# A change to a kernel

A Trainium2 kernel in raw Bass. Each change is traced through the code before it is run; then its result is given, and at the end why.

## The inputs

From the reference program:

~~~python
kernel_name = 'mk_prb_d1_jaxref_r8_12c2d6'
~~~

The reference program's inputs, by name, type and shape:

~~~text
L0_attn_hidden_states: float32 [4, 512, 512]
L0_attn_Wq: float32 [4096, 512]
L0_attn_Wk: float32 [1024, 512]
L0_attn_Wv: float32 [1024, 512]
L0_attn_Wo: float32 [512, 4096]
L0_attn_Wg: float32 [4096, 512]
L0_attn_Win: float32 [32, 512]
L0_attn_dt_bias: float32 [32]
L0_attn_A_log_bias: float32 [32]
L0_attn_gnorm_w: float32 [128]
L0_ffn_router_w: float32 [512, 16]
L0_ffn_router_b: float32 [16]
L0_ffn_router_bias: float32 [16]
L0_ffn_ew1: float32 [16, 512, 128]
L0_ffn_eb1: float32 [16, 128]
L0_ffn_ew2: float32 [16, 512, 128]
L0_ffn_eb2: float32 [16, 128]
L0_ffn_ew3: float32 [16, 128, 512]
L0_ffn_eb3: float32 [16, 512]
L0_ffn_sw1: float32 [512, 256]
L0_ffn_sb1: float32 [256]
L0_ffn_sw2: float32 [512, 256]
L0_ffn_sb2: float32 [256]
L0_ffn_sw3: float32 [256, 512]
L0_ffn_sb3: float32 [512]
~~~

## The kernel

This version passes the check below. Parts that the changes do not touch are left out, as marked.

~~~python
from contextlib import ExitStack
import numpy as np
import concourse.bass as bass
from concourse import mybir
F32 = mybir.dt.float32
F32R = mybir.dt.float32r
I32 = mybir.dt.int32
ALU = mybir.AluOpType
ACT = mybir.ActivationFunctionType
AX = mybir.AxisListType
P = 128
HID = 512
KC = HID // P
H, KV, D = 32, 8, 128
HG = H // KV
B, L = 4, 512
NCH = L // P
HALVES = 2
ROWS = B // HALVES
NT = ROWS * NCH
NTA = HALVES * NT
TOK = NT * P
E, GROUPS = 16, 4
EG = E // GROUPS
PICKS = 2
MT = NTA * PICKS + E
# ... lines 27 to 37 left out
RT = E + E * E + MT
def build(nc, x, order, wq, wg, wkv, wo, wlog, dtb, alog, gnw, rb, rbias, ws1, wm, brow, b1, b2, rtab, cos, sin,
          gdram, xnd, xts, coefd, rld, bdram, slotmap, part, osd, out):
    ctx = ExitStack()
    with ctx:
        place = {}
        def sb(name, shape, dt=F32):
            t = ctx.enter_context(nc.sbuf_tensor(name, shape, dt))
            place[name] = (nc.sbuf_base - 4 * int(np.prod(shape[1:])), shape)
            return t
        def as_f32(name):
            offset, shape = place[name]
# ... lines 50 to 57 stand in the diff
        dt = coef[:, 1]
        wdec = coef[:, 2]
        cdec = coef[:, 3]
        hcoef = sb("hcoef", [P, ROWS, 4, NCH, HG])
        slots = sb("slots", [P, NTA * PICKS], I32)
        gates = sb("gates", [P, NTA * PICKS])
        tokid = sb("tokid", [P, NTA], I32)
        sidx = sb("sidx", [P, 2 * PICKS], I32)
# ... lines 66 to 73 stand in the diff
        wol = sb("wol", [P, HG, 512], F32R)
        wkvh = sb("wkvh", [P, KC, 256], F32R)
        wkvl = sb("wkvl", [P, KC, 256], F32R)
        stage = sb("stage", [P, 2, 512])
        qh = sb("qh", [P, HG, 512], F32R)
        ql = sb("ql", [P, HG, 512], F32R)
        kh = sb("kh", [P, 512], F32R)
        kl = sb("kl", [P, 512], F32R)
        knh = sb("knh", [P, 3, P], F32R)
        knl = sb("knl", [P, 3, P], F32R)
        vh = sb("vh", [P, 512], F32R)
        vl = sb("vl", [P, 512], F32R)
        vf = sb("vf", [P, 512])
# ... lines 87 to 94 stand in the diff
        gbc = sb("gbc", [P, 2, 512])
        gm = sb("gm", [P, 2, 512])
        wfh = sb("wfh", [P, 512], F32R)
# ... lines 98 to 100 left out
        stl = sb("stl", [P, 512], F32R)
# ... lines 102 to 109 left out
        onesr = sb("onesr", [P, P], F32R)
# ... lines 111 to 120 left out
        rmseps = sb("rmseps", [P, 1])
        one = sb("one", [P, 1])
        def flat(t):
# ... lines 124 to 130 stand in the diff
        wlh = wgfh[:, 0:KC * LW].rearrange("p (k n) -> p k n", k=KC)
        wll = wgfl[:, 0:KC * LW].rearrange("p (k n) -> p k n", k=KC)
        wlraw = rflat[:, 0:KC * LW].rearrange("p (k n) -> p k n", k=KC)
        brraw = gmflat[0:E + 1, 0:768]
        brh, brl = wgfh[0:E + 1, 1024:1792], wgfl[0:E + 1, 1024:1792]
        bst = zhf[:, 0:6 * NTA].rearrange("p (t n) -> p t n", t=NTA)
        mv = zhf[:, 128:128 + 2 * NTA].rearrange("p (t n) -> p t n", t=NTA)
# ... lines 138 to 149 left out
        def xt_parts(t):
            if t < NT:
                ts = slice(t * P, (t + 1) * P)
# ... lines 153 to 157 left out
        m12 = gflat[:, 768:1280].rearrange("p (k t n) -> p k t n", k=PICKS, t=NTA)
# ... lines 159 to 163 left out
        limits, below, tileno = rtb[:, 0:E], rtb[:, E:E + E * E], rtb[:, E + E * E:RT]
        qflat, lflat = flat(qhf), flat(qlf)
        def ranks(i):
            return qflat[:, i * 256:(i + 1) * 256].rearrange("p (t n) -> p t n", t=NTA)
        before_t = [ranks(0), ranks(1)]
# ... lines 169 to 185 stand in the diff
        w3h = [woh[:, j, :] for j in range(2)]
        w3l = [wol[:, j, :] for j in range(2)]
# ... lines 188 to 193 left out
        mgs = [gmflat[:, 256 + j * P:256 + (j + 1) * P] for j in range(2)]
        mht = [gmflat[:, 512 + j * P:512 + (j + 1) * P] for j in range(2)]
# ... lines 196 to 212 stand in the diff
        per_step = dict(
            proj=10, tr=2, score=4, cstate=3, yinter=3, yintra=4, ssq=4, oproj=4,
            vraw=1, ropehi=5, vhi=1, knhi=1, dec=4, expg=3, vwhi=3, whi=4, sthi=3, tanh=4, ysq=4, ssqc=4,
            rsln=1, rms=1, zhi=4,
            coef=1, roperd=5, rope=5, q3lo=1, knlo=1, wsc=4, wlo=4, vwlo=3, stt=3, stlo=3, yt=3, y=4, gated=4, u=4, z=4, accd=4,
            ropelo=4, vlo=1, gmask=4, zlo=4,
# ... lines 219 to 245 left out
        xn_out = [sem(f"xn_out{j}") for j in range(4)]
# ... lines 247 to 261 left out
        b3_in = sem("b3_in")
# ... lines 263 to 273 left out
        slots_made = sem("slots_made")
# ... lines 275 to 277 left out
        u_up = sem("u_up")
        u_act = sem("u_act")
        u_silu = sem("u_silu")
        u_mul = sem("u_mul")
        u_hi = sem("u_hi")
# ... lines 283 to 289 stand in the diff
        m12_hi = sem("m12_hi")
        m12_lo = sem("m12_lo")
# ... lines 292 to 295 left out
        mx_lo = sem("mx_lo")
# ... lines 297 to 299 left out
        m_h = sem("m_h")
        m_ht = sem("m_ht")
        mh_hi = sem("mh_hi")
# ... lines 303 to 312 stand in the diff
        def value(name, s, half, k):
            n = per_step[name]
# ... lines 315 to 317 left out
        class At:
            def __init__(self, eng, s, half):
                self.eng, self.s, self.half = eng, s, half
            def wait(self, name, k):
                self.put(S[name], value(name, self.s, self.half, k))
            def before(self, name, k):
                self.put(S[name], value(name, self.s, self.half, k - per_step[name]))
            def put(self, semaphore, count):
                if self.eng is nc.sync:
                    hold(self.eng, semaphore, count)
# ... lines 328 to 331 left out
        def hold(eng, semaphore, count):
            eng.wait_ge(semaphore, count)
            eng.sem_inc(passed, 1)
# ... lines 335 to 339 left out
        def u_count(half, f):
            return half * 4 + f + 1
        def shared_base(half):
            return piece_base(half) + 6 + 14 * KV
        def z_lo(pool, at, c, hi=zh, lo=zl):
            at.wait("zhi", c + 1)
            nc.gpsimd.tensor_tensor(lo[:], yb[:, c, :], hi[:].bitcast(F32), ALU.subtract).then_inc(S["zlo"], 1)
        block = ctx.enter_context(nc.Block())
        @block.sync
        def _(sp):
# ... lines 350 to 352 left out
            sp.sem_inc(m12_lo, 2)
# ... lines 354 to 359 left out
            for j in range(XQ):
                if j < 4:
                    sp.dma_start(acc[:, 2 * j:2 * j + 2, :], xv[:, 2 * j:2 * j + 2, :]).then_inc(x_in[j], 16)
                else:
                    sp.dma_start((gate, yb)[j - 4][:], xv[:, 4 * j - 8:4 * j - 4, :]).then_inc(x_in[j], 16)
# ... lines 365 to 371 left out
            for t in range(NTA + 1):
                if t > NT:
                    hold(sp, xt_lo, t)
                    for k in range(2):
                        hi_lo = (qh, ql)[k]
                        sp.dma_start(xts[k, :, t - 1 - NT, :], plain(hi_lo[:, (t - 1) % 4, :])).then_inc(
                            xts_out[(t - 1) % 4], 16)
                if t < NTA:
                    hold(sp, xt_made, t + 1)
                    sp.dma_start(xnd[t], xring[t % 4]).then_inc(xn_out[t % 4], 16)
# ... lines 382 to 395 left out
            def attention(half):
                with sp.Fori(0, KV) as kv:
                    kvn = (kv + 1) % KV
                    for b in range(ROWS):
                        s = half * STEPS + kv * ROWS + b
                        at = At(sp, s, half)
                        def gload(c):
# ... lines 403 to 412 left out
                            sp.dma_start(gbc[:, c % 2, :].rearrange("p (h i) -> p h i", h=HG), src).then_inc(
# ... lines 414 to 416 left out
                        def row(w, k, j):
# ... lines 418 to 447 left out
            def shared_bias(half):
                hold(sp, br_out, 48)
                At(sp, half * STEPS + STEPS, half).wait("oproj", 4)
                sp.dma_start(plain(b3s), bdram[E, :, 256:768]).then_inc(b3_in, 16)
# ... lines 452 to 459 left out
            sp.dma_start(rtb, rtab.partition_broadcast(P)).then_inc(rt_in, 16)
            for blk in range(2):
# ... lines 462 to 464 left out
                for k in range(2):
                    src = xts[k, :, blk * NCH:(blk + 1) * NCH, :].rearrange("p t (k n) -> p k t n", k=KC)
                    for kc in range(KC):
                        dst = plain((xnh, xnl)[k][:, kc, blk * L:(blk + 1) * L])
                        sp.dma_start(dst.rearrange("p (t n) -> p t n", t=NCH), src[:, kc]).then_inc(xn_in[blk], 16)
# ... lines 470 to 473 left out
            hold(sp, u_add, 8)
            sp.dma_start(part.rearrange("t p n -> p t n"), acc[:]).then_inc(part_out, 16)
            hold(sp, part_out, 16)
            sp.dma_start(acc[:], xv[:, NT:NTA, :]).then_inc(x1_in, 16)
            attention(1)
            shared_pieces(1)
# ... lines 480 to 519 stand in the diff
            made = [0]
            def link(ins):
                made[0] += 1
                ins.then_inc(const_made, 1)
                pool.wait_ge(const_made, made[0])
# ... lines 525 to 539 left out
            def split_lo(half, n, hi_out, lo_out):
                pool.wait_ge(wsplit_hi, piece_base(half) + n[0] + 1)
                g.tensor_tensor(lo_out, stage[:, n[1], 0:lo_out.shape[-1]], hi_out.bitcast(F32), ALU.subtract).then_inc(wsplit_lo, 1)
            for t in range(NTA):
                if t % NT == 0:
                    pool.wait_ge(ln_rstd, t // NT + 1)
                if t >= 4:
                    pool.wait_ge(xn_out[t % 4], 16 * (t // 4))
                    pool.wait_ge(xt_tr, t - 3)
                g.tensor_scalar(xring[t % 4], xtile(t), mv[:, t, 0:1], rstd[:, t:t + 1], ALU.subtract,
                                ALU.mult).then_inc(xt_made, 1)
# ... lines 551 to 558 left out
            for j in range(4):
                pool.wait_ge(xn_out[j], 16 * 4)
# ... lines 561 to 564 left out
            def attention(half):
                with pool.Fori(0, KV) as kv:
                    for b in range(ROWS):
# ... lines 568 to 571 left out
                        def gmasked(c):
# ... lines 573 to 577 left out
                            g.tensor_tensor(gm[:, c % 2, :].rearrange("p (h i) -> p h i", h=HG),
                                            gbc[:, c % 2, :].rearrange("p (h i) -> p h i", h=HG),
                                            amask[:].unsqueeze(1).broadcast_to([P, HG, P]),
                                            ALU.add).then_inc(S["gmask"], 1)
                        def rope_lo(i, hi, lo):
                            at.wait("ropehi", i + 1)
                            g.tensor_tensor(lo, t2[:, (5 * b + i) % 2, :], hi.bitcast(F32),
                                            ALU.subtract).then_inc(S["ropelo"], 1)
# ... lines 586 to 595 left out
                        g.tensor_tensor(vl[:], vf[:], vh[:].bitcast(F32), ALU.subtract).then_inc(S["vlo"], 1)
# ... lines 597 to 606 left out
                        for c in range(NCH - 1):
# ... lines 608 to 618 left out
                            elif half == 1 and c == 0:
                                g.tensor_copy(sidx[:], slots[:, bass.ds(kv * 4, 4)]).then_inc(sc_copied, 1)
                                g.tensor_copy(stok[:], tokid[:, bass.ds(kv * 2, 2)]).then_inc(sc_copied, 1)
# ... lines 622 to 626 left out
            def flush(half):
# ... lines 628 to 634 left out
                at.wait("zlo", 4)
            def h_lo(half, f):
                pool.wait_ge(u_hi, u_count(half, f))
                g.tensor_tensor(HL[f], gm[:, f % 2, :], HH[f].bitcast(F32), ALU.subtract).then_inc(u_lo, 1)
# ... lines 639 to 641 left out
            g.memset(yb[:], 0.0).then_inc(cleared, 1)
# ... lines 643 to 648 left out
            pool.wait_ge(slots_made, 1)
            attention(1)
            flush(1)
            def gather_x(k):
                if k >= 4:
                    pool.wait_ge(mx_tr, k - 3)
                g.indirect_dma_start(xraw[k % 4], None, xnd.rearrange("t p n -> (t p) n"),
                                     bass.IndirectOffsetOnAxis(ap=idxt[:, k:k + 1], axis=0)).then_inc(mx_in[k % 4], 16)
            pool.wait_ge(idx_in, 16)
            pool.wait_ge(u_up, u_count(1, 0))
# ... lines 659 to 666 stand in the diff
                if t >= 4:
                    pool.wait_ge(cb, t - 3)
                for k in range(PICKS):
                    r = (PICKS * t + k) % 8
                    g.indirect_dma_start(picked[r], None, osd.rearrange("p i n -> (p i) n"),
# ... lines 672 to 686 stand in the diff
            a = nc.scalar
            def split_hi(half, n, hi_out):
                act.wait_ge(stg[n[1]], ((piece_base(half) + n[0] - n[1]) // 2 + 1) * 16)
                a.activation(hi_out, stage[:, n[1], 0:hi_out.shape[-1]], ACT.Copy).then_inc(wsplit_hi, 1)
# ... lines 691 to 698 left out
            a.activation(gn[:], gn[:], ACT.Copy, scale=0.5).then_inc(aseq, 1)
            a.activation(b1t[:], b1t[:], ACT.Copy, scale=0.5).then_inc(aseq, 1)
# ... lines 701 to 703 left out
            a.activation(wlh, wlraw, ACT.Copy).then_inc(wl_hi, 1)
            for r in range(HALVES):
                act.wait_ge(ln_stats, r + 1)
                ts = slice(r * NT, (r + 1) * NT)
                a.activation(rstd[:, ts], mv[:, ts, 1], ACT.Sqrt, bias=lneps[:, 0:1]).then_inc(ln_std, 1)
                for t in range(r * NT, (r + 1) * NT):
# ... lines 710 to 712 left out
                    a.activation(xt_parts(t)[0], PJ[t % 2][:].rearrange("p (k n) -> p k n", k=KC),
                                 ACT.Copy).then_inc(xt_hi, 1)
# ... lines 715 to 717 left out
            a.activation(brh, brraw, ACT.Copy).then_inc(br_hi, 1)
# ... lines 719 to 730 left out
            def rms_batch(at, half):
                at.before("ssqc", 4)
                a.activation(rs[:], rs[:], ACT.Ln, scale=1.0 / D, bias=rmseps[:, 0:1]).then_inc(S["rsln"], 1)
                at.wait("rsln", 1)
                a.activation(rs[:], rs[:], ACT.Exp, scale=-0.5).then_inc(S["rms"], 1)
            def z_hi(at, c, hi=zh):
# ... lines 737 to 741 left out
                a.activation(hi[:], yb[:, c, :], ACT.Copy).then_inc(S["zhi"], 1)
            def attention(half):
                with act.Fori(0, KV) as kv:
                    for b in range(ROWS):
# ... lines 746 to 751 left out
                        def rope_hi(i, hi):
                            at.wait("rope", i + 1)
                            a.activation(hi, t2[:, (5 * b + i) % 2, :], ACT.Copy).then_inc(S["ropehi"], 1)
# ... lines 755 to 808 left out
                        for c in range(NCH):
# ... lines 810 to 812 left out
                            a.activation(wfh[:], gm[:, c % 2, :], ACT.Copy).then_inc(S["whi"], 1)
                            if c < 3:
# ... lines 815 to 822 left out
                                a.activation(sth[:], st[:], ACT.Copy).then_inc(S["sthi"], 1)
# ... lines 824 to 828 left out
                            if c:
                                at.wait("ssq", c)
                                a.activation(rs[:, c - 1, :], TR[:], ACT.Copy).then_inc(S["ssqc"], 1)
                            at.wait("y", c + 1)
                            a.activation(y2[:], yb[:, c, :], ACT.Square).then_inc(S["ysq"], 1)
                        at.wait("ssq", 4)
                        a.activation(rs[:, 3, :], TR[:], ACT.Copy).then_inc(S["ssqc"], 1)
# ... lines 836 to 845 left out
            def h_act(half, f):
                act.wait_ge(u_up, u_count(half, f))
                if f >= 2:
                    act.wait_ge(u_mul, u_count(half, f - 2))
                    act.wait_ge(u_lo, u_count(half, f - 2))
                bias = b1t[:, f % 2:f % 2 + 1]
                a.activation(t2[:, f % 2, :], UP[f % 2][0][:], ACT.Identity, scale=0.5, bias=bias)
                a.activation(gm[:, f % 2, :], UP[f % 2][0][:], ACT.Tanh, scale=0.5, bias=bias).then_inc(u_act, 1)
            def h_hi(half, f):
                act.wait_ge(u_mul, u_count(half, f))
                a.activation(HH[f], gm[:, f % 2, :], ACT.Copy).then_inc(u_hi, 1)
# ... lines 857 to 864 left out
            for f in (2, 3):
                h_act(0, f)
                h_hi(0, f)
            act.wait_ge(u_down, NT)
            for j in range(4):
                split_hi(1, (2 + j, j % 2), wqh[:, j, :])
# ... lines 871 to 883 stand in the diff
            def x_hi(k):
                act.wait_ge(mx_tr, k + 1)
                a.activation(mxh[k % 2], MX[k % 2][:].rearrange("p (k n) -> p k n", k=KC), ACT.Copy).then_inc(mx_hi, 1)
            def evict(i):
                act.wait_ge(m_dn, i + 1 + 4)
                if i >= 4:
                    act.wait_ge(mo_out[i % 4], mo_from + 16 * (i // 4))
                a.activation(mo[i % 4], MO[i % 2][:], ACT.Copy).then_inc(m_ev, 1)
# ... lines 892 to 905 stand in the diff
                a.activation(mth[i % 2], MU[i % 2][:, 0:P], ACT.Tanh, scale=0.5).then_inc(m_tanh, 1)
                if i + 2 < MT:
                    x_hi(i + 2)
                act.wait_ge(m_ht, i + 1)
                a.activation(mhh[i % 4], MH[:, 0:P], ACT.Copy, scale=0.5).then_inc(mh_hi, 1)
                if i + 2 < MT:
# ... lines 912 to 914 left out
                if i + 1 < MT:
                    w3_hi(i + 1)
                if i:
# ... lines 918 to 926 stand in the diff
                nc.tensor.matmul(out_, a_hi, b_hi, start=first, stop=False)
                nc.tensor.matmul(out_, a_hi, b_lo, start=False, stop=False)
                return nc.tensor.matmul(out_, a_lo, b_hi, start=False, stop=last)
# ... lines 930 to 960 left out
            def out_proj(at, c, heads=range(HG), hi=zh, lo=zl, bank=OU):
                if heads[0] == 0:
                    at.wait("zlo", c + 1)
# ... lines 964 to 972 left out
            def attention(half):
                with pe.Fori(0, KV) as kv:
                    for b in range(ROWS):
                        s = half * STEPS + kv * ROWS + b
                        at = At(pe, s, half)
                        rows = slice(b * L, (b + 1) * L)
                        if half == 1:
                            pe.wait_ge(xn_in[b], 16 * 2 * KC)
                        def weights(n):
                            pe.wait_ge(wsplit_lo, piece_base(half) + kv * 14 + 6 + n + 2)
# ... lines 983 to 1061 left out
                        if half == 1:
                            pe.wait_ge(u_add, NT)
# ... lines 1064 to 1103 left out
            def shared_up(half, f):
                blk, j = f // 2, f % 2
                rows = slice(blk * L, (blk + 1) * L)
                for i, bank in enumerate(UP[f % 2]):
                    for k in range(KC):
                        ws = slice(i * 512 + k * P, i * 512 + (k + 1) * P)
                        ins = mm3(bank[:], FW[j][0][:, ws], FW[j][1][:, ws], xnh[:, k, rows], xnl[:, k, rows], k == 0,
                                  k == KC - 1)
                ins.then_inc(u_up, 1)
            def first_ups(half):
                at = At(pe, half * STEPS + STEPS, half)
                pe.wait_ge(wsplit_lo, shared_base(half) + 2)
                at.before("gated", 4)
                shared_up(half, 0)
                pe.wait_ge(wsplit_lo, shared_base(half) + 4 + 2)
# ... lines 1119 to 1134 stand in the diff
            for f in (2, 3):
                pe.wait_ge(u_mul, u_count(0, f - 2))
                shared_up(0, f)
            at = At(pe, STEPS, 0)
            at.wait("accd", 4)
            pe.wait_ge(b3_in, 16)
            shared_down(0, 0)
            pe.wait_ge(u_mul, u_count(0, 2))
# ... lines 1143 to 1145 left out
            nc.tensor.matmul(PJ[1][:, 0:NTA * E], ones[:], mflat, start=True, stop=True).then_inc(rk_done, 1)
# ... lines 1147 to 1151 left out
            def turn_x(k):
                pe.wait_ge(mx_in[k % 4], 16 * (k // 4 + 1))
                if k >= 2:
                    pe.wait_ge(mx_lo, k - 1)
# ... lines 1156 to 1159 left out
            def expert_up(i):
                pe.wait_ge(mx_lo, i + 1)
                pe.wait_ge(m12_lo, i + 1 + 2)
                pe.wait_ge(mb_in[i % 4], 32 * (i // 4 + 1))
                if i >= 2:
                    pe.wait_ge(m_h, i - 1)
# ... lines 1166 to 1170 left out
                nc.tensor.matmul(bank, onesr[0:2, :], mb12[i % 4], start=False, stop=True).then_inc(m_up, 1)
            def turn_h(i):
                pe.wait_ge(m_h, i + 1)
                if i:
                    pe.wait_ge(mh_lo, i)
                nc.tensor.transpose(MH[:, 0:P], mht[i % 2], ident[:]).then_inc(m_ht, 1)
            def expert_down(i):
                pe.wait_ge(mh_lo, i + 1)
                pe.wait_ge(m3_lo, i + 1 + 2)
                if i >= 2:
                    pe.wait_ge(m_ev, i - 1)
# ... lines 1182 to 1210 stand in the diff
            n = [0]
            dve.wait_ge(const_made, CONSTS)
            dve.wait_ge(const_in, 16 * CONST_DMAS)
            def link(ins):
                n[0] += 1
                ins.then_inc(dseq, 1)
                dve.wait_ge(dseq, n[0])
# ... lines 1218 to 1222 left out
            def aggregate(r):
# ... lines 1224 to 1227 left out
                ts = slice(r * NT, (r + 1) * NT)
                v.reciprocal(rstd[:, ts], rstd[:, ts]).then_inc(ln_rstd, 1)
            def low_parts(t):
# ... lines 1231 to 1234 left out
                v.tensor_tensor(lo, PJ[t % 2][:].rearrange("p (k n) -> p k n", k=KC), plain(hi),
                                ALU.subtract).then_inc(xt_lo, 1)
# ... lines 1237 to 1241 left out
            v.tensor_tensor(wll, wlraw, plain(wlh), ALU.subtract).then_inc(wl_lo, 1)
# ... lines 1243 to 1251 left out
            v.tensor_tensor(brl, brraw, plain(brh), ALU.subtract).then_inc(br_lo, 1)
# ... lines 1253 to 1267 left out
            v.tensor_scalar(dd, uu, 1.0, None, ALU.subtract).then_inc(to_act, 1)
# ... lines 1269 to 1278 left out
            v.tensor_tensor(gg, gg, bc(nA[:], [P, NTA, H], 1), ALU.mult).then_inc(g_made, 1)
# ... lines 1280 to 1302 left out
            def attention(half):
                with dve.Fori(0, KV) as kv:
                    for b in range(ROWS):
# ... lines 1306 to 1364 left out
                        v.tensor_tensor(ql[:, 3, :], t2[:, (5 * b + 4) % 2, :], qh[:, 3, :].bitcast(F32),
                                        ALU.subtract).then_inc(S["q3lo"], 1)
                        at.wait("knhi", 1)
                        v.tensor_tensor(knl[:], TR[:, 0:3 * P].rearrange("p (a b) -> p a b", a=3),
                                        knh[:].bitcast(F32), ALU.subtract).then_inc(S["knlo"], 1)
# ... lines 1370 to 1372 left out
                        for c in range(NCH):
# ... lines 1374 to 1376 left out
                            v.tensor_tensor(wfl[:], gm[:, c % 2, :], wfh[:].bitcast(F32),
                                            ALU.subtract).then_inc(S["wlo"], 1)
# ... lines 1379 to 1396 left out
                            if c:
                                at.wait("yinter", c)
                                at.wait("expg", c)
                                v.tensor_tensor(yb[:, c, :], YE[:], yb[:, c, :], ALU.mult).then_inc(S["yt"], 1)
                            if c < 3:
                                at.wait("sthi", c + 1)
                                v.tensor_tensor(stl[:], st[:], sth[:].bitcast(F32), ALU.subtract).then_inc(
                                    S["stlo"], 1)
                            at.wait("yintra", c + 1)
                            if c:
                                at.wait("yt", c)
                                v.tensor_tensor(yb[:, c, :], YI[:], yb[:, c, :], ALU.add).then_inc(S["y"], 1)
                            else:
                                at.wait("zlo", 1)
                                v.tensor_copy(yb[:, 0, :], YI[:]).then_inc(S["y"], 1)
# ... lines 1412 to 1414 left out
                        for c in range(NCH):
# ... lines 1416 to 1421 left out
                            v.tensor_tensor(yv, yv, gate[:, :, c * P:(c + 1) * P], ALU.mult).then_inc(S["u"], 1)
# ... lines 1423 to 1426 left out
            def flush_acc(half):
                at = At(dve, half * STEPS + STEPS, half)
                for c in range(NCH):
                    late_acc(at, c, 1, TOU[c])
            def h_mul(half, f):
                gv = gm[:, f % 2, :]
                dve.wait_ge(u_act, u_count(half, f))
                v.scalar_tensor_tensor(gv, gv, 1.0, t2[:, f % 2, :], ALU.add, ALU.mult).then_inc(u_silu, 1)
# ... lines 1435 to 1445 stand in the diff
                for i, pick in enumerate((first, second)):
                    link(v.tensor_reduce(mx1[:, :, 0], left, AX.X, ALU.max))
                    link(v.tensor_tensor(work, left, mx1.broadcast_to(shape), ALU.is_equal))
                    link(v.tensor_tensor(work, work, bc(orderb[:, 0:m], shape, 1), ALU.mult))
                    link(v.tensor_reduce(mx1[:, :, 0], work, AX.X, ALU.max))
                    link(v.tensor_tensor(pick, work, mx1.broadcast_to(shape), ALU.is_equal))
# ... lines 1452 to 1454 left out
            def route_scores():
                dve.wait_ge(rt_in, 32)
                link(v.tensor_reduce(mx1[:, :, 0], rlg, AX.X, ALU.max))
                v.tensor_tensor(sm, rlg, mx1.broadcast_to([P, NTA, E]), ALU.subtract).then_inc(rsoft, 1)
# ... lines 1459 to 1471 left out
            def route_experts():
                best_two(m1, m2, mk, E, sm, rk)
                v.tensor_tensor(msum, m1, m2, ALU.add).then_inc(rk_made, 1)
            def summed(out_, in_):
                link(v.tensor_reduce(out_, in_, AX.X, ALU.add))
            def over_picks(t):
                return t.unsqueeze(1).broadcast_to([P, PICKS, NTA, E])
            def route_slots():
# ... lines 1480 to 1482 left out
                v.tensor_tensor(pos, inclusive, msum, ALU.subtract).then_inc(rk_read, 1)
# ... lines 1484 to 1492 left out
                link(v.tensor_tensor(cmp_e, count.unsqueeze(2).broadcast_to([P, E, E]),
                                     limits.unsqueeze(1).broadcast_to([P, E, E]), ALU.is_gt))
                summed(ntl, cmp_e)
                link(v.tensor_tensor(cmp_e, ntl.unsqueeze(1).broadcast_to([P, E, E]),
                                     below.rearrange("p (e k) -> p e k", e=E), ALU.mult))
                summed(base_e, cmp_e)
# ... lines 1499 to 1523 stand in the diff
            route_scores()
            h_mul(0, 1)
            route_groups()
            flush_acc(0)
            h_mul(0, 2)
# ... lines 1529 to 1532 left out
            add_shared(0, 1)
            dve.wait_ge(cf_in, 16)
            dve.wait_ge(cleared, 2)
            attention(1)
            flush_z(1)
# ... lines 1538 to 1543 stand in the diff
                                ALU.subtract).then_inc(mx_lo, 1)
# ... lines 1545 to 1560 stand in the diff
                dve.wait_ge(m_gs, i + 1)
                if i >= 2:
                    dve.wait_ge(m_ht, i - 1)
                v.tensor_tensor(mht[i % 2], mgs[i % 2], MU[i % 2][:, P:2 * P], ALU.mult).then_inc(m_h, 1)
                if i + 2 < MT:
                    x_low(i + 2)
                dve.wait_ge(mh_hi, i + 1)
                v.scalar_tensor_tensor(mhl[i % 4], MH[:, 0:P], 0.5, plain(mhh[i % 4]), ALU.mult,
                                       ALU.subtract).then_inc(mh_lo, 1)
                if i + 2 < MT:
# ... lines 1571 to 1580 stand in the diff
                dve.wait_ge(pk_in[t % 4], pk_from + 32 * (t // 4 + 1))
                for k in range(PICKS):
                    r = (PICKS * t + k) % 8
                    if k:
# ... lines 1585 to 1601 stand in the diff
    import concourse.bacc as bacc
    from concourse.bass_utils import run_bass_kernel_spmd
    a = {k: np.asarray(w) for k, w in inputs.items()}
# ... lines 1605 to 1611 left out
    def up(ws):
        w = ws.reshape(HID, 2, P).transpose(1, 0, 2)
        return w.reshape(2, KC, P, P).transpose(0, 2, 1, 3).reshape(2, P, HID)
    shared = np.concatenate([up(ffn["sw1"]), up(ffn["sw2"]), ffn["sw3"].reshape(2, P, HID)], axis=2)
    slice0 = np.concatenate([shared[0], np.zeros((P, HID), np.float32)], axis=1).reshape(1, P, KC, 512).transpose(0, 2, 1, 3)
    w12 = np.concatenate([ffn["ew1"], ffn["ew2"]], axis=2).reshape(E, KC, P, 2 * P).transpose(0, 2, 1, 3)
    wm = np.concatenate([w12.reshape(E, P, KC * 2 * P), ffn["ew3"]], axis=2)
    brow = np.concatenate([
# ... lines 1620 to 1626 stand in the diff
        wg=by_group(att["Wg"], HG * D),
        wkv=np.concatenate([by_group(att["Wk"], D), by_group(att["Wv"], D)], axis=3)
        .reshape(KV, 2, 2, P, 2 * D).transpose(0, 1, 3, 2, 4).reshape(KV, 2, P, 4 * D),
        wo=att["Wo"].reshape(HID, KV, HG, D).transpose(1, 2, 3, 0),
        wlog=np.concatenate([att["Win"].T, ffn["router_w"]], axis=1).reshape(KC, P, LW).transpose(1, 0, 2),
        dtb=att["dt_bias"], alog=att["A_log_bias"], gnw=att["gnorm_w"].reshape(D, 1),
# ... lines 1633 to 1659 left out
~~~

## The check

Each version is built for the chip and then run in the instruction-level simulator with its race detector on. The run must end, and the outputs must be finite and agree with the reference within bounds. A version can fail by a data race, a semaphore race, a deadlock, NaN or inf, wrong values, a read of memory that it has not written, or a refusal by the build. The simulator fills memory that was never written with NaN and refuses most reads of bytes that still belong to an earlier tile.

## Change 1, to the kernel above

~~~diff
--- before.py
+++ after.py
@@ -50,8 +50,13 @@
             return nc.alloc_sbuf_tensor_at(name + "_f32", shape, F32, offset=offset)
         def pb(name):
             return ctx.enter_context(nc.psum_tensor(name, [P, 512], F32))
+        gate = sb("gate", [P, HG, 512])
+        yb = sb("yb", [P, NCH, 512])
         xnh = sb("xnh", [P, KC, TOK], F32R)
         xnl = sb("xnl", [P, KC, TOK], F32R)
+        wqh = sb("wqh", [P, KC, 512], F32R)
+        wql = sb("wql", [P, KC, 512], F32R)
+        experts = nc.alloc_sbuf_tensor_at("experts", [P, E, 1024], F32, offset=place["gate"][0])
         acc = sb("acc", [P, NT, HID])
         coef = sb("coef", [P, 4, NT, H])
         negG = coef[:, 0]
@@ -66,8 +71,6 @@
         stok = sb("stok", [P, 2], I32)
         idxt = sb("idxt", [P, MT], I32)
         etab = sb("etab", [1, MT], I32)
-        wqh = sb("wqh", [P, KC, 512], F32R)
-        wql = sb("wql", [P, KC, 512], F32R)
         wgh = sb("wgh", [P, KC, 512], F32R)
         wgl = sb("wgl", [P, KC, 512], F32R)
         woh = sb("woh", [P, HG, 512], F32R)
@@ -87,8 +90,6 @@
         t1 = sb("t1", [P, 512])
         t2 = sb("t2", [P, 2, 512])
         y2 = sb("y2", [P, 512])
-        gate = sb("gate", [P, HG, 512])
-        yb = sb("yb", [P, NCH, 512])
         rs = sb("rs", [P, NCH, 512])
         zh = sb("zh", [P, 512], F32R)
         zl = sb("zl", [P, 512], F32R)
@@ -124,7 +125,8 @@
             return t[:].rearrange("p a b -> p (a b)")
         def plain(t):
             return t.bitcast(F32)
-        khf, klf, vhf, vlf, zhf, qhf, qlf = [as_f32(name) for name in ("kh", "kl", "vh", "vl", "zh", "qh", "ql")]
+        khf, klf, vhf, vlf, zhf, qhf, qlf, wghf, wglf = [
+            as_f32(name) for name in ("kh", "kl", "vh", "vl", "zh", "qh", "ql", "wgh", "wgl")]
         gflat, rflat, yflat, gmflat = flat(gate), flat(rs), flat(yb), flat(gm)
         wgfh, wgfl, wqfh, wqfl = flat(wgh), flat(wgl), flat(wqh), flat(wql)
         xring = [t2[:, 0, :], t2[:, 1, :], gbc[:, 0, :], gbc[:, 1, :]]
@@ -169,17 +171,17 @@
         tot, pos = ranks(2), ranks(3)
         cmp_e = qflat[:, 1024:1280].rearrange("p (e k) -> p e k", e=E)
         ntl, base_e, end_e = [qflat[:, 1280 + i * 16:1296 + i * 16] for i in range(3)]
-        rr, bb = [qflat[:, 1344 + i * 32:1376 + i * 32].rearrange("p (k t) -> p k t", k=PICKS) for i in range(2)]
-        ri = qflat[:, 1408:1440].bitcast(I32)
-        rq = qflat[:, 1440:1472]
+        rr, bb, ee_ = [qflat[:, 1344 + i * 32:1376 + i * 32].rearrange("p (k t) -> p k t", k=PICKS)
+                       for i in range(3)]
+        ri = qflat[:, 1440:1472].bitcast(I32)
+        rq = qflat[:, 1472:1504]
         prod = y2[:].rearrange("p (k t n) -> p k t n", k=PICKS, t=NTA)
-        cmp_t = lflat[0:1, 0:MT * (E - 1)].rearrange("p (i e) -> p i e", i=MT)
-        ef = lflat[0:1, 768:768 + MT]
+        cmp_t = lflat[0:1, 0:(MT - E) * (E - 1)].rearrange("p (i e) -> p i e", i=MT - E)
+        ef = lflat[0:1, 768:768 + MT - E]
         HH = [kh[:], vh[:], zh[:], wfh[:]]
         HL = [kl[:], vl[:], zl[:], wfl[:]]
         FW = [(wqfh, wqfl), (wgfh, wgfl)]
         b3s = sth[0:2, :]
-        raw12 = [gflat[:, j * 1024:(j + 1) * 1024] for j in range(2)]
         raw3 = [gbc[:, j, :] for j in range(2)]
         w12h = [flat(qh)[:, j * 1024:(j + 1) * 1024] for j in range(2)]
         w12l = [flat(ql)[:, j * 1024:(j + 1) * 1024] for j in range(2)]
@@ -196,17 +198,17 @@
         mhh = [vwh[:, j * P:(j + 1) * P] for j in range(4)]
         mhl = [vwl[:, j * P:(j + 1) * P] for j in range(4)]
         mo = [rs[:, j, :] for j in range(4)]
-        mb12 = [t[0:2, o:o + 256] for t in (zh, zl) for o in (0, 256)]
+        mb12 = [stl[0:2, 0:256], stl[0:2, 256:512], flat(knh)[0:2, 0:256], flat(knl)[0:2, 0:256]]
         mb3 = [t[0:2, j, :] for t in (woh, wol) for j in (2, 3)]
         picked = [gate[:, j, :] for j in range(4)] + [qhf[:, j, :] for j in range(4)]
-        partb = [yb[:, j, :] for j in range(4)]
+        partb = [t[:, j, :] for t in (wghf, wglf) for j in range(4)]
         PJ = [pb("PJ0"), pb("PJ1")]
         SC, TR, YI, YE, CS, OU = [pb(n) for n in ("SC", "TR", "YI", "YE", "CS", "OU")]
         LG = [SC, YI]
         TZ = [(zh, zl), (wfh, wfl), (vwh, vwl), (sth, stl)]
         TOU = [OU, YE, YI, SC]
         UP = [(PJ[0], PJ[1]), (TR, CS)]
-        DN = [OU, YE, YI, SC]
+        DN = [[OU, YE, YI, SC], [YI] * NCH]
         MX, MU, MH, MO = [PJ[0], PJ[1]], [TR, CS], SC, [OU, YE]
         def sem(name):
             return ctx.enter_context(nc.semaphore(name))
@@ -283,7 +285,7 @@
         u_lo = sem("u_lo")
         u_down = sem("u_down")
         u_add = sem("u_add")
-        m12_in = [sem("m12_in0"), sem("m12_in1")]
+        m12_in = [sem(f"m12_in{j}") for j in range(4)]
         m3_in = [sem("m3_in0"), sem("m3_in1")]
         mb_in = [sem(f"mb_in{j}") for j in range(4)]
         mx_in = [sem(f"mx_in{j}") for j in range(4)]
@@ -303,10 +305,9 @@
         mh_lo = sem("mh_lo")
         m_dn = sem("m_dn")
         m_ev = sem("m_ev")
-        part_in, part_from = xn_out, 16 * 4
+        part_in = sem("part_in")
         mo_out, mo_from = xts_out, 32 * 2
         pk_in, pk_from = mx_in, 16 * (MT // 4)
-        part_free = [sem(f"part_free{j}") for j in range(4)]
         cb_one = sem("cb_one")
         cb = sem("cb")
         out_done = sem("out_done")
@@ -480,40 +481,52 @@
             at = At(sp, 2 * STEPS, 1)
             hold(sp, sc_out, 16 * 4 * KV)
             sp.dma_start(idxt[:], slotmap.rearrange("(p i) o -> p (i o)", p=P)).then_inc(idx_in, 16)
-            at.before("u", 4)
-            at.before("expg", 3)
-            at.before("gmask", 4)
-            def weights(k, par, four):
-                e = sp.value_load(etab[0:1, bass.ds(k, 1)], min_val=0, max_val=E - 1)
-                row = wm[bass.ds(e, 1), :, :].rearrange("o p n -> (o p) n")
-                hold(sp, m12_lo, k + 1)
-                sp.dma_start(raw12[par], row[:, 0:1024]).then_inc(m12_in[par], 16)
+            def load_up(e):
+                sp.dma_start(experts[:, e, :], wm[e, :, 0:1024]).then_inc(m12_in[e % 4], 16)
+            def load_down(row, k, par):
                 hold(sp, m3_lo, k + 1)
                 sp.dma_start(raw3[par], row[:, 1024:1536]).then_inc(m3_in[par], 16)
-                bias = bdram[bass.ds(e, 1), :, :].rearrange("o r n -> (o r) n")
+            def load_bias(bias, k, four):
                 hold(sp, m_dn, k + 1)
                 sp.dma_start(plain(mb12[four]), bias[:, 0:256]).then_inc(mb_in[four], 16)
                 sp.dma_start(plain(mb3[four]), bias[:, 256:768]).then_inc(mb_in[four], 16)
+            at.before("u", 4)
+            load_up(0)
+            load_up(1)
+            at.before("expg", 3)
+            at.before("gmask", 4)
+            for e in range(2):
+                load_down(wm[e], e, e)
+            at.wait("zlo", 4)
+            load_up(2)
+            load_up(3)
+            shared_bias(1)
+            for e in range(2):
+                load_bias(bdram[e], e, e)
+            hold(sp, u_up, u_count(1, 3))
+            for e in range(2, E):
+                load_down(wm[e], e, e % 2)
+                load_bias(bdram[e], e, e % 4)
+                if e + 2 < E:
+                    if e + 2 == E - 4:
+                        hold(sp, u_down, 2 * NT)
+                    load_up(e + 2)
             hold(sp, slots_made, 1)
-            at.wait("zlo", 4)
-            shared_bias(1)
-            with sp.Fori(0, MT // 4) as q:
+            with sp.Fori(E // 4, MT // 4) as q:
                 for j in range(4):
-                    weights(q * 4 + j, j % 2, j)
-            for t in range(4):
-                sp.dma_start(partb[t], part[t]).then_inc(part_in[t], 16)
+                    k = q * 4 + j
+                    e = sp.value_load(etab[0:1, bass.ds(k, 1)], min_val=0, max_val=E - 1)
+                    load_down(wm[bass.ds(e, 1), :, :].rearrange("o p n -> (o p) n"), k, j % 2)
+                    load_bias(bdram[bass.ds(e, 1), :, :].rearrange("o r n -> (o r) n"), k, j)
+            for t in range(NT):
+                sp.dma_start(partb[t], part[t]).then_inc(part_in, 16)
             for t in range(NT):
                 hold(sp, cb, t + 1)
-                sp.dma_start(out[0, t], partb[t % 4]).then_inc(part_free[t % 4], 16)
-                if t < 4:
-                    hold(sp, part_free[t], 16)
-                    sp.dma_start(partb[t], part[t + 4]).then_inc(part_in[t], 16)
+                sp.dma_start(out[0, t], partb[t]).then_inc(out_done, 16)
             for t in range(NT):
                 hold(sp, cb, NT + t + 1)
                 sp.dma_start(out[1, t], acc[:, t, :]).then_inc(out_done, 16)
-            for done in part_free:
-                sp.wait_ge(done, 32)
-            sp.wait_ge(out_done, 16 * NT)
+            sp.wait_ge(out_done, 16 * NTA)
         @block.gpsimd
         def _(pool):
             g = nc.gpsimd
@@ -659,8 +672,8 @@
             At(pool, 2 * STEPS, 1).before("u", 4)
             for k in range(4):
                 gather_x(k)
-            h_lo(1, 0)
-            h_lo(1, 1)
+            for f in range(4):
+                h_lo(1, f)
             for k in range(4, MT):
                 gather_x(k)
             def gather_picked(t):
@@ -672,15 +685,10 @@
                                          bass.IndirectOffsetOnAxis(ap=slots[:, PICKS * t + k:PICKS * t + k + 1],
                                                                    axis=0)).then_inc(pk_in[t % 4], 16)
             pool.wait_ge(m_up, MT)
+            pool.wait_ge(m12_lo, MT + 2)
             for j in range(4):
                 pool.wait_ge(mo_out[j], mo_from + 16 * (MT // 4))
-            for t in range(4):
-                gather_picked(t)
-            h_lo(1, 2)
-            for t in range(4, 7):
-                gather_picked(t)
-            h_lo(1, 3)
-            for t in range(7, NTA):
+            for t in range(NTA):
                 gather_picked(t)
         @block.scalar
         def _(act):
@@ -871,13 +879,17 @@
             act.wait_ge(cleared, 2)
             attention(1)
             flush(1)
-            h_act(1, 0)
-            h_hi(1, 0)
-            h_act(1, 1)
-            h_hi(1, 1)
+            later = {}
+            def load_number(k):
+                later[k] = act.value_load(etab[0:1, k:k + 1], min_val=0, max_val=E - 1)
             def w12_hi(k):
-                act.wait_ge(m12_in[k % 2], 16 * (k // 2 + 1))
-                a.activation(w12h[k % 2], raw12[k % 2], ACT.Copy).then_inc(m12_hi, 1)
+                if k < E:
+                    act.wait_ge(m12_in[k % 4], 16 * (k // 4 + 1))
+                    raw = experts[:, k, :]
+                else:
+                    raw = experts[:, bass.ds(later[k], 1), :].rearrange("p o n -> p (o n)")
+                act.wait_ge(m12_lo, k + 1)
+                a.activation(w12h[k % 2], raw, ACT.Copy).then_inc(m12_hi, 1)
             def w3_hi(k):
                 act.wait_ge(m3_in[k % 2], 16 * (k // 2 + 1))
                 a.activation(w3h[k % 2], raw3[k % 2], ACT.Copy).then_inc(m3_hi, 1)
@@ -892,14 +904,25 @@
             def store(i):
                 act.wait_ge(m_ev, i + 1)
                 act.dma_start(osd[:, i, :], mo[i % 4]).then_inc(mo_out[i % 4], 16)
+            h_act(1, 0)
+            h_hi(1, 0)
+            h_act(1, 1)
+            h_hi(1, 1)
             w12_hi(0)
+            h_act(1, 2)
+            h_hi(1, 2)
             w12_hi(1)
+            h_act(1, 3)
+            h_hi(1, 3)
             x_hi(0)
             x_hi(1)
             At(act, 2 * STEPS, 1).wait("oproj", 4)
             w3_hi(0)
-            act.wait_ge(u_lo, u_count(1, 1))
+            act.wait_ge(u_lo, u_count(1, 3))
+            act.wait_ge(slots_made, 1)
             for i in range(MT):
+                if E <= i + 3 < MT:
+                    load_number(i + 3)
                 act.wait_ge(m_up, i + 1)
                 if i >= 2:
                     act.wait_ge(m_gs, i - 1)
@@ -918,9 +941,6 @@
                     store(i - 1)
             evict(MT - 1)
             store(MT - 1)
-            for f in (2, 3):
-                h_act(1, f)
-                h_hi(1, f)
         @block.tensor
         def _(pe):
             def mm3(out_, a_hi, a_lo, b_hi, b_lo, first, last):
@@ -1119,16 +1139,16 @@
                 at.before("ssqc", 4)
                 at.before("stt", 3)
                 shared_up(half, 1)
-            def shared_down(half, blk):
+            def shared_down(half, blk, tiles=range(NCH)):
                 pe.wait_ge(u_lo, u_count(half, 2 * blk + 1))
-                for t in range(NCH):
-                    if blk:
-                        pe.wait_ge(u_add, half * NT + t + 1)
+                for t in tiles:
+                    if half or blk:
+                        pe.wait_ge(u_add, half * NT + (blk * NCH + t if half else t + 1))
                     ts = slice(t * P, (t + 1) * P)
                     for j in range(2):
-                        mm3(DN[t][:], HH[2 * blk + j][:, ts], HL[2 * blk + j][:, ts], FW[j][0][:, 1024:1536],
+                        mm3(DN[half][t][:], HH[2 * blk + j][:, ts], HL[2 * blk + j][:, ts], FW[j][0][:, 1024:1536],
                             FW[j][1][:, 1024:1536], j == 0, False)
-                    nc.tensor.matmul(DN[t][:], onesr[0:2, :], b3s, start=False, stop=True).then_inc(u_down, 1)
+                    nc.tensor.matmul(DN[half][t][:], onesr[0:2, :], b3s, start=False, stop=True).then_inc(u_down, 1)
             attention(0)
             first_ups(0)
             flush(0)
@@ -1182,29 +1202,26 @@
                 mm3(MO[i % 2][:], mhh[i % 4], mhl[i % 4], w3h[i % 2], w3l[i % 2], True, False)
                 nc.tensor.matmul(MO[i % 2][:], onesr[0:2, :], mb3[i % 4], start=False, stop=True).then_inc(
                     m_dn, 1)
-            pe.wait_ge(u_mul, u_count(1, 0))
+            for f in (2, 3):
+                pe.wait_ge(u_mul, u_count(1, f - 2))
+                shared_up(1, f)
+            pe.wait_ge(u_mul, u_count(1, 2))
             turn_x(0)
             turn_x(1)
-            pe.wait_ge(u_mul, u_count(1, 1))
+            pe.wait_ge(u_mul, u_count(1, 3))
             at = At(pe, 2 * STEPS, 1)
             at.wait("accd", 4)
+            pe.wait_ge(b3_in, 32)
             for i in range(MT):
                 expert_up(i)
                 if i + 2 < MT:
                     turn_x(i + 2)
+                if i < NT:
+                    shared_down(1, i // NCH, [i % NCH])
                 if i:
                     expert_down(i - 1)
                 turn_h(i)
             expert_down(MT - 1)
-            pe.wait_ge(mx_lo, MT)
-            shared_up(1, 2)
-            pe.wait_ge(m_h, MT)
-            shared_up(1, 3)
-            pe.wait_ge(m_ev, MT)
-            pe.wait_ge(mh_lo, MT)
-            pe.wait_ge(b3_in, 32)
-            shared_down(1, 0)
-            shared_down(1, 1)
         @block.vector
         def _(dve):
             v = nc.vector
@@ -1435,11 +1452,11 @@
                 dve.wait_ge(u_silu, u_count(half, f))
                 v.scalar_tensor_tensor(gv, UP[f % 2][1][:], b2t[:, f % 2:f % 2 + 1], gv, ALU.add,
                                        ALU.mult).then_inc(u_mul, 1)
-            def add_shared(half, blk):
-                for t in range(NCH):
+            def add_shared(half, blk, tiles=range(NCH)):
+                for t in tiles:
                     dve.wait_ge(u_down, half * NT + blk * NCH + t + 1)
                     tile = acc[:, blk * NCH + t, :]
-                    v.tensor_tensor(tile, tile, DN[t][:], ALU.add).then_inc(u_add, 1)
+                    v.tensor_tensor(tile, tile, DN[half][t][:], ALU.add).then_inc(u_add, 1)
             def best_two(first, second, vals, m, rest, work):
                 shape = [P, NTA, m]
                 left = vals
@@ -1499,25 +1516,31 @@
                 link(v.tensor_tensor(end_e, base_e, ntl, ALU.add))
                 link(v.tensor_tensor(prod, m12, over_picks(pos), ALU.mult))
                 summed(rr, prod)
-                based = base_e.unsqueeze(1).broadcast_to([P, NTA, E])
-                for k in range(PICKS):
-                    ins = v.tensor_tensor(prod[:, k], m12[:, k], based, ALU.mult)
-                link(ins)
-                summed(bb, prod)
+                numbers = tileno[:, 0:E]
+                link(v.scalar_tensor_tensor(base_e, base_e, float(E - 1), numbers, ALU.add, ALU.subtract))
+                for table, result in ((base_e, bb), (numbers, ee_)):
+                    for k in range(PICKS):
+                        ins = v.tensor_tensor(prod[:, k], m12[:, k], table.unsqueeze(1).broadcast_to([P, NTA, E]),
+                                              ALU.mult)
+                    link(ins)
+                    summed(result, prod)
                 link(v.tensor_tensor(prod, m12, over_picks(sc_), ALU.mult))
                 summed(gates[:].rearrange("p (t k) -> p k t", k=PICKS), prod)
                 rflat2 = rr.rearrange("p k t -> p (k t)")
                 bflat = bb.rearrange("p k t -> p (k t)")
+                eflat = ee_.rearrange("p k t -> p (k t)")
                 link(v.tensor_copy(ri, rflat2))
                 link(v.tensor_scalar(ri, ri, 7, None, ALU.logical_shift_right))
                 link(v.tensor_copy(rq, ri))
+                link(v.scalar_tensor_tensor(bflat, rq, 1.0, bflat, ALU.min, ALU.mult))
+                link(v.tensor_tensor(bflat, bflat, eflat, ALU.add))
                 link(v.scalar_tensor_tensor(bflat, rflat2, float(MT), bflat, ALU.mult, ALU.add))
                 link(v.scalar_tensor_tensor(bflat, rq, float(1 - P * MT), bflat, ALU.mult, ALU.add))
                 link(v.tensor_copy(slots[:].rearrange("p (t k) -> p k t", k=PICKS), bb))
-                link(v.tensor_tensor(cmp_t, tileno[0:1].unsqueeze(2).broadcast_to([1, MT, E - 1]),
-                                     end_e[0:1, 0:E - 1].unsqueeze(1).broadcast_to([1, MT, E - 1]), ALU.is_ge))
+                link(v.tensor_tensor(cmp_t, tileno[0:1, 0:MT - E].unsqueeze(2).broadcast_to([1, MT - E, E - 1]),
+                                     end_e[0:1, 0:E - 1].unsqueeze(1).broadcast_to([1, MT - E, E - 1]), ALU.is_ge))
                 summed(ef, cmp_t)
-                v.tensor_copy(etab[:], ef).then_inc(slots_made, 1)
+                v.tensor_copy(etab[:, E:MT], ef).then_inc(slots_made, 1)
             attention(0)
             flush_z(0)
             h_mul(0, 0)
@@ -1538,6 +1561,7 @@
             h_mul(1, 0)
             h_mul(1, 1)
             flush_acc(1)
+            h_mul(1, 2)
             def x_low(k):
                 dve.wait_ge(mx_hi, k + 1)
                 v.tensor_tensor(mxl[k % 2], MX[k % 2][:].rearrange("p (k n) -> p k n", k=KC), plain(mxh[k % 2]),
@@ -1545,16 +1569,27 @@
             def w3_low(k):
                 dve.wait_ge(m3_hi, k + 1)
                 v.tensor_tensor(w3l[k % 2], raw3[k % 2], plain(w3h[k % 2]), ALU.subtract).then_inc(m3_lo, 1)
+            later = {}
+            def load_number(k):
+                later[k] = dve.value_load(etab[0:1, k:k + 1], min_val=0, max_val=E - 1)
             def w12_low(k):
                 dve.wait_ge(m12_hi, k + 1)
-                v.tensor_tensor(w12l[k % 2], raw12[k % 2], plain(w12h[k % 2]), ALU.subtract).then_inc(m12_lo, 1)
+                if k < E:
+                    raw = experts[:, k, :]
+                else:
+                    raw = experts[:, bass.ds(later[k], 1), :].rearrange("p o n -> p (o n)")
+                v.tensor_tensor(w12l[k % 2], raw, plain(w12h[k % 2]), ALU.subtract).then_inc(m12_lo, 1)
             w12_low(0)
+            w12_low(1)
+            h_mul(1, 3)
             x_low(0)
             x_low(1)
-            w12_low(1)
             w3_low(0)
-            dve.wait_ge(u_lo, u_count(1, 1))
+            dve.wait_ge(u_lo, u_count(1, 3))
+            dve.wait_ge(slots_made, 1)
             for i in range(MT):
+                if E <= i + 3 < MT:
+                    load_number(i + 3)
                 dve.wait_ge(m_tanh, i + 1)
                 v.scalar_tensor_tensor(mgs[i % 2], mth[i % 2], 1.0, MU[i % 2][:, 0:P], ALU.add, ALU.mult).then_inc(
                     m_gs, 1)
@@ -1571,10 +1606,12 @@
                     w12_low(i + 2)
                 if i + 1 < MT:
                     w3_low(i + 1)
+                if i < NT:
+                    add_shared(1, i // NCH, [i % NCH])
             def add_picked(t):
                 if t < NT:
-                    tile = partb[t % 4]
-                    dve.wait_ge(part_in[t % 4], part_from + 16 * (t // 4 + 1))
+                    tile = partb[t]
+                    dve.wait_ge(part_in, 16 * NT)
                 else:
                     tile = acc[:, t - NT, :]
                     dve.wait_ge(u_add, t + 1)
@@ -1585,17 +1622,7 @@
                         dve.wait_ge(cb_one, t + 1)
                     v.scalar_tensor_tensor(tile, picked[r], gates[:, PICKS * t + k:PICKS * t + k + 1], tile, ALU.mult,
                                            ALU.add).then_inc((cb_one, cb)[k], 1)
-            add_picked(0)
-            add_picked(1)
-            h_mul(1, 2)
-            for t in range(2, 5):
-                add_picked(t)
-            h_mul(1, 3)
-            add_shared(1, 0)
-            for t in range(5, NT):
-                add_picked(t)
-            add_shared(1, 1)
-            for t in range(NT, NTA):
+            for t in range(NTA):
                 add_picked(t)
 _OUT = (HALVES, NT, P, HID)
 def kernel(**inputs):
@@ -1620,7 +1647,7 @@
         np.concatenate([ffn["eb1"], ffn["eb2"], ffn["eb3"]], axis=1),
         np.concatenate([np.zeros((1, 2 * P), np.float32), ffn["sb3"].reshape(1, HID)], axis=1)])
     rows = np.arange(E)
-    rtab = np.concatenate([rows * P, (rows[:, None] > rows[None, :]).reshape(-1), np.arange(MT)]).astype(np.float32)
+    rtab = np.concatenate([(rows + 1) * P, (rows[:, None] > rows[None, :]).reshape(-1), np.arange(MT)]).astype(np.float32)
     arrays = dict(
         x=att["hidden_states"].reshape(HALVES, NT, P, HID),
         wq=np.concatenate([by_group(att["Wq"], HG * D), slice0]),
~~~

### Trace

1. Hunks in order.
- Layout: `gate`, `yb`, `wqh`, `wql` move around `xnh`, `xnl`; `experts` aliases from `gate`. `wghf`, `wglf` views appear.
- Routing scratch in `qflat` gains `ee_`; `cmp_t`, `ef` shrink to MT-E; `raw12` goes.
- `mb12` moves to `stl`, `knh`, `knl`; `partb` becomes eight tiles in `wgh`, `wgl`; `DN[1]` is YI four times.
- `m12_in` has four semaphores; `part_in` is new; `part_free` goes.
- SP: static loads for k<16, a Fori over q=4..11, new output tail.
- Pool: all four `h_lo(1, f)` come early; gathers wait on `m12_lo`.
- ACT and DVE: h 2 and 3 move ahead of the experts; `value_load` for k>=16; `add_shared` is interleaved.
- PE: `shared_up(1, 2..3)` early, `shared_down` one tile per i<8.
- Routing math: static tile e for each expert, extras from tile 16; `rtab` limits become (rows+1)*P.

2. Does `experts` fit exactly? [P,16,1024] fp32 is 65536 bytes. gate 8192 + yb 8192 + xnh 16384 + xnl 16384 + wqh 8192 + wql 8192 = 65536. Experts 0-1 lie in gate, 2-3 in yb, 4-7 in xnh, 8-11 in xnl, 12-13 in wqh, 14-15 in wql. The move adds no space.

3. Is each region dead when loaded? Experts 0,1: `at.before("u", 4)` at s=2*STEPS covers the last gate read; the `m12` masks in gate end before `slots_made`, which Pool awaits before attention(1), and DVE builds them before its own attention(1). Experts 2,3: `at.wait("zlo", 4)` follows the last yb reads, since zlo awaits zhi. Experts 4-11: `hold(sp, u_up, u_count(1, 3))`, count 8, covers the last shared_up. Experts 12-15: at e=10, `hold(sp, u_down, 2 * NT)` = 16 covers FW[0] in wqh and wql. Every region closes.

4. Can two loads in flight meet one `m12_in` wait? load_up(4) shares semaphore 0 with load_up(0). It follows load_down(2), which holds m3_lo 3, met by w3_low(0) over a base of 2 (the m3_lo preset is in left-out lines; w3's PE wait of i+1+2 agrees). DVE runs w12_low(0) and (1) before it, hence after ACT's waits. In general load_up(e+2) follows w3_low(e-2), issued in DVE trip e-3 just after w12_low(e-1), past expert e-2. e=4: w3_low(2), w12_low(3). e=13: load_up(15) after w3_low(11), past expert 11. One load per semaphore is outstanding.

5. Do reads for k>=16 need a DMA wait? Before k=16 ACT has waited for k=12..15, each at 64, so all sixteen loads landed; DVE follows through `m12_hi`. The removed DMA hold on `m12_lo` is replaced by `act.wait_ge(m12_lo, k + 1)`: k=0 and 1 pass on the preset 2, k=2 needs w12_low(0). PE's reads of `w12h` are covered by `m_up` i+1 before w12_hi(i+2).

6. Who writes etab? `v.tensor_copy(etab[:, E:MT], ef)`, 32 columns. Static code never reads 0..15. load_number starts at i=13 for k=16 and w12_hi(16) runs at i=14, so the dict key exists. Last: load_number(47) at i=44, used at i=45. ACT and DVE each wait `slots_made`; SP holds it before q=4. Each engine loads its own register. The dict keeps 32 values; at most a few are live, and nothing printed shows a limit reached.

7. Routing numbers. Count 300: limits 128, 256, 384 give ntl=2, three tiles with the static one. Count 128 gives 0; count 0 gives 0; count 2048 gives 15. Extras total at most 32. `end_e` is taken before `base_e` becomes base+15-e. rq=0: min(rq,1)=0, tile e. rq=2: base+15, then the final `1 - P * MT` factor adds 2, tile 16+base+1, the second extra. Slot = 48*(rank-128*rq)+tile, correct. Extra tile i maps to the count of ends <= i, at most 15. The scratch slices 1344, 1376, 1408, 1440, 1472 each span 32 and do not overlap; values stay below 2^24.

8. Early h 2,3: do they cycle? PE shared_up(1,2) needs u_mul(1,0); ACT w12_hi(0), h_act(1,2), then h_hi(1,2) needs h_mul(1,2), which DVE runs after flush_acc(1). DVE w12_low(0) needs w12_hi(0), already issued; w12_low(1) needs w12_hi(1), after h_hi(1,2), satisfied. h_mul(1,3) needs h_act(1,3), whose waits are u_up for f=3 and u_mul and u_lo for f=1. Pool h_lo follows u_hi in the same order. The chain proceeds. gm and t2 reuse is covered by h_act's waits; mgs and mht in gm start after u_lo 8. PE's turn_x waits u_mul(1,2) for PJ0 and PJ1, and expert_up(0) waits u_mul(1,3) for TR and CS.

9. Is YI single-buffered safely? Tile n waits u_add 8+n. PE trip 0 waits 8, trip 1 waits 9, given at the end of DVE trip 0; trip 7 waits 15. DVE trip 0 needs turn_h(0), w12_hi(2) and w3_hi(1), none of which needs PE trip 1. ACT's evict(i-1) comes before w3_hi(i+1), which DVE trip i needs; it waits for expert_down(i-1) in PE trip i, which needs DVE only up to trip i-1. MO uses OU and YE, MH uses SC, so YI is not shared in the loop. acc was written by flush_acc, and PE waited accd 4 before the first u_down, so DVE's reread is ordered.

10. SP progress: load_bias(e) holds m_dn e+1, base 4, thus expert_down(e-4). e=10 needs expert_down(6) and w3_low(8), trips 7; u_down 16 comes in PE trip 7; load_up(12) is wanted at ACT trip 10. No cycle appears.

11. `mb12` bytes: stl is written after `shared_bias(1)` waits oproj 4, and the knh and knl slots after u_up 8, both past PE's attention reads. A [2,256] slice fits stl halves and the 384-wide knh. b3s stays in sth. HH[2..3] are zh and wfh, live during the experts; zh no longer carries biases. The homes of mxh, xraw and mth are in left-out lines, so their overlap with wfh, wfl, stl, knh or knl is not decided here.

12. Tail: partb loads follow the u_down 16 hold, so FW[1] is dead. `part_in` is waited at its full 128; the Trainium skill's DMA page says that with two DMAs in flight on one semaphore a wait for the earlier one's count can pass before it has fully landed, and here only the full sum is used. out_done totals 16*16=256. picked in gate is written after m12_lo MT+2, past both readers of experts 0,1; picked in qh after m_up MT. `t >= 4` awaits cb t-3.

13. Forecast: no printed line leads to a fault. The riskiest new access is the load of experts 12-15 over wqh and wql while shared_down still runs; `hold(sp, u_down, 2 * NT)` closes it. The residue is the unseen placement of mxh and xraw and register use. A pass is expected.

Verdict before the run: it passes the check (chance of passing: 77 in 100).

### Result

The version passed the check. It also gave the right result on a Trainium2 chip.

## Why change 1 passed

A near version failed with a semaphore race:

~~~text
SemaphoreRace: Activation (I-3128) waits for semaphore $221 m12_in0 >= 16, which can be met by SP (I-815) (incremented it to 16) and also by SP (I-829) (incremented it to 32): on hardware the wait may pass after either.
~~~

From that version to this one:

~~~diff
--- before.py
+++ after.py
@@ -286,5 +286,5 @@
         u_down = sem("u_down")
         u_add = sem("u_add")
-        m12_in = [sem("m12_in0"), sem("m12_in1")]
+        m12_in = [sem(f"m12_in{j}") for j in range(4)]
         m3_in = [sem("m3_in0"), sem("m3_in1")]
         mb_in = [sem(f"mb_in{j}") for j in range(4)]
@@ -483,5 +483,5 @@
             sp.dma_start(idxt[:], slotmap.rearrange("(p i) o -> p (i o)", p=P)).then_inc(idx_in, 16)
             def load_up(e):
-                sp.dma_start(experts[:, e, :], wm[e, :, 0:1024]).then_inc(m12_in[e % 2], 16)
+                sp.dma_start(experts[:, e, :], wm[e, :, 0:1024]).then_inc(m12_in[e % 4], 16)
             def load_down(row, k, par):
                 hold(sp, m3_lo, k + 1)
@@ -885,5 +885,5 @@
             def w12_hi(k):
                 if k < E:
-                    act.wait_ge(m12_in[k % 2], 16 * (k // 2 + 1))
+                    act.wait_ge(m12_in[k % 4], 16 * (k // 4 + 1))
                     raw = experts[:, k, :]
                 else:
~~~

The easiest break is the prefetch of expert weights. SP issues `load_up(0)` and `load_up(1)`, then `load_up(2)` and `load_up(3)` after `at.wait("zlo", 4)`. No hold in between depends on ACT's `w12_hi(0)`, so loads 0 and 2 can both be in flight.

With `m12_in[e % 2]` they share `m12_in0`. The message shows this: ACT's wait for 16 can be met by SP I-815 (to 16) or I-829 (to 32). With `e % 2` the first two increments of `m12_in0` are those of loads 0 and 2, and the only wait for 16 on it is the one in `w12_hi(0)`. The Trainium skill's DMA page gives the chip side: engines finish independently, so a later DMA's early increments can fill the count before the first has landed. Wrong data from the near version on a chip is not run.

`m12_in = [sem(f"m12_in{j}") for j in range(4)]`, with `e % 4` in the load and `16 * (k // 4 + 1)` in the wait, puts the next sharer of `m12_in0` at `load_up(4)`. That load follows `load_down(2)`, whose `hold(sp, m3_lo, k + 1)` needs 3, the increment of `w3_low(0)`. DVE runs `w12_low(0)` first, and that awaits `w12_hi(0)`, so ACT's wait is over. Later loads keep this order: `load_up(6)` follows `w3_low(2)`, which comes after `w12_low(3)`. The rule comes from the message and that page.

The trace in hindsight. The forecast was right. Step 4 decided it: it asked whether two loads can meet one `m12_in` wait and closed it through `m3_lo`. The recount agrees: `load_up(4)` needs `m3_lo` 3, `load_up(12)` needs `u_down` 16 and `expert_down(6)`, and `out_done` reaches 256. Step 13 ranked experts 12-15 as riskiest, while the near failure sat at step 4's place. The base of 2 on `m3_lo` in step 4 rested on left-out lines. Steps 6 and 11 left register use and the homes of `mxh`, `xraw` and `mth` open; the passing simulator and chip runs settle that neither harmed those runs.

To carry over. When a change prefetches DMA loads deeper, count how many loads on each completion semaphore can be issued before the consumer's wait for the earlier one is over. Each load that shares a semaphore and that the consumer's wait does not count needs a chain of waits running through that consumer's wait or through the completion of the earlier loads that it counted.
